# A change to a kernel

A Trainium2 kernel in raw Bass. Each change is traced through the code before it is run; then its result is given, and at the end why.

## The inputs

From the reference program:

~~~python
kernel_name = 'mk_gnn_preln_d4_gnn_r64_c71d2c'
~~~

The reference program's inputs, by name, type and shape:

~~~text
x: float32 [100000, 128]
src: int32 [50000]
dst: int32 [50000]
edge_attr_64: float32 [50000, 64]
edge_weight: float32 [50000]
L0_gnn_W1: float32 [320, 256]
L0_gnn_b1: float32 [256]
L0_gnn_W2: float32 [256, 128]
L0_gnn_b2: float32 [128]
L1_gnn_W: float32 [128, 128]
L1_gnn_b: float32 [128]
L2_gnn_W1: float32 [128, 512]
L2_gnn_b1: float32 [512]
L2_gnn_W2: float32 [512, 128]
L2_gnn_b2: float32 [128]
L3_gnn_W: float32 [128, 128]
L3_gnn_b: float32 [128]
~~~

## The kernel

This version passes the check below. Parts that the changes do not touch are left out, as marked.

~~~python
import concourse.bass as bass
from concourse import mybir
from contextlib import ExitStack
F32 = mybir.dt.float32
F32R = mybir.dt.float32r
I32 = mybir.dt.int32
ALU = mybir.AluOpType
ACT = mybir.ActivationFunctionType
AX = mybir.AxisListType
D = 128
N = 100000
E = 50000
NODE_TURNS = -(-N // 512)
# ... lines 14 to 24 left out
TILES = WINDOW // 128
# ... lines 26 to 31 left out
class Turn:
# ... lines 33 to 35 left out
    def slot(self, d=2):
        assert self.stride % d == 0
        return self.const % d
    def use(self, d=2):
        return self.const // d if self.i is None else i_times(self.i, self.stride // d) + self.const // d
# ... lines 41 to 52 left out
        def at(k):
            if i is None and not 0 <= const - k < part.count:
                return None
            return Turn(i, const - k, 0 if i is None else unroll)
# ... lines 57 to 64 left out
def wait_past(eng, sem, value):
    if not isinstance(value, int) or value > 0:
        eng.wait_ge(sem, value)
class Steps:
    def __init__(self, eng, sem, per_turn):
        self.eng, self.sem, self.per_turn, self.turn, self.done = eng, sem, per_turn, None, 0
    def begin(self, turn):
        self.turn, self.done = turn, 0
    def inc(self, instruction):
        self.done += 1
        instruction.then_inc(self.sem, 1)
    def wait(self):
        self.eng.wait_ge(self.sem, self.turn.n * self.per_turn + self.done)
    def end(self):
        assert self.done == self.per_turn, (self.done, self.per_turn)
def build(nc, x, src, dst, ea, ew, m1_w1, m1_b1, m1_w2, m1_b2, l1_w, l1_b, g_w1, g_b1, g_w2, g_b2, l3_w, l3_b, out):
    ctx = ExitStack()
    def sb(name, shape, dt=F32):
        return ctx.enter_context(nc.sbuf_tensor(name, shape, dt))
    def sem(name):
        return ctx.enter_context(nc.semaphore(name))
    def dram(name, shape, dt=F32):
        return nc.dram_tensor(name, shape, dt, kind="Internal").ap()
    with ctx:
# ... lines 89 to 136 left out
        win_w = sb("win_w", [128, NODE_TURNS, TILES])
# ... lines 138 to 157 left out
        dinv = sb("dinv", [128, 4 * NODE_TURNS])
        rows = sb("rows", [128, 2, 8, 128])
        xn = sb("xn", [128, 8, 128])
        xw = sb("xw", [128, 2, 4, 128])
# ... lines 162 to 171 left out
        stats = sb("stats", [128, 8, 6])
        mv = sb("mv", [128, 2, 8, 2])
        sd = sb("sd", [128, 2, 8])
        rstd = sb("rstd", [128, 2, 8])
        nmr = sb("nmr", [128, 2, 8])
        cnt = sb("cnt", [128, 4])
        off = sb("off", [128, 4])
        off2 = sb("off2", [128, 4])
        hTs, hTd = sb("hTs", [128, 512]), sb("hTd", [128, 512])
        eT = sb("eT", [64, 512])
        ehid = sb("ehid", [128, 2, 512])
        mout = sb("mout", [128, 2, 4, 128])
        dout = sb("dout", [128, 2, 4, DW])
        na = sb("na", [128, 4, 512])
        nb = sb("nb", [128, 4, 4 * DW])
        nt = sb("nt", [128, 4, 512])
        no = sb("no", [128, 4, 512])
        ntmp = sb("ntmp", [128, 2, 512])
        nT = sb("nT", [128, 2, 512])
        nhid = sb("nhid", [128, 4, 512])
        nstats = sb("nstats", [128, 4, 6])
        nmv = sb("nmv", [128, 2, 4, 2])
        nsd = sb("nsd", [128, 2, 8])
# ... lines 195 to 201 stand in the diff
        zero_ready = sem("zero_set")
        d1_row_ready = sem("d1_row_set")
        ready = sem("constants_ready")
        loads = sem("constants_loaded")
        pad_ready = sem("pad_index_set")
        lists_in = sem("lists_in")
        lists_float = sem("lists_float")
        lists_out = sem("lists_out")
        spare_set = sem("spare_group_set")
        tables = sem("tables_loaded")
        x1_set = sem("x1_set")
        dummies_set = sem("dummy_rows_set")
        targets_set = sem("d1_and_s3_set")
        gates = sem("pool_gates")
        sp_gates = sem("sp_gates")
        tables_f = sem("tables_float")
# ... lines 218 to 222 left out
        class Edge:
            def __init__(self, tag, norm=True, lead=False):
                self.gidx_ready = sem(f"{tag}_gidx_ready")
                self.loaded = [sem(f"{tag}_loaded{u}") for u in range(4)]
                self.gathered = self.loaded[0:2]
# ... lines 228 to 231 left out
                self.summed = sem(f"{tag}_summed")
# ... lines 233 to 237 left out
                if norm:
                    self.var_ready = sem(f"{tag}_var_ready")
                    self.sd_ready = sem(f"{tag}_sd_ready")
                    self.norm_ready = sem(f"{tag}_norm_ready")
                    self.xn_ready = sem(f"{tag}_xn_ready")
        node_loaded = [sem(f"node_loaded{u}") for u in range(4)]
        node_stored = [sem(f"node_stored{u}") for u in range(4)]
        class Flow:
# ... lines 246 to 250 left out
            def loaded(self, t):
                return self.loads_before + self.loads * (t.use(4) + 1)
            def slot_stored(self, t):
                return self.stores_before + self.stores * t.use(4)
        class Node(Flow):
            def __init__(self, tag, loads, stores, after, own):
                super().__init__(loads, stores, after)
                self.result = sem(f"{tag}_result")
                self.inputs_read = sem(f"{tag}_inputs_read") if "inputs" in own else self.result
# ... lines 260 to 265 left out
        mlp, wag, gc1, gc2, gra = Edge("mlp", lead=True), Edge("wag", lead=True), Edge("gc1", norm=False), Edge("gc2", norm=False), Edge("gra")
        n_x2 = Node("n_x2", 2, 3, None, ("inputs", "dve"))
        n_gcn = Node("n_gcn", 1, 2, n_x2, ("inputs", "turn"))
        n_x3 = Node("n_x3", 2, 1, n_gcn, ("dve",))
        n_out = Node("n_out", 2, 1, n_x3, ("turn", "dve"))
        class Windowed(Flow):
            def __init__(self, e, n, loads, stores, after):
                super().__init__(loads, stores, after)
                self.e, self.n = e, n
                self.gidx_ready, self.gathered = e.gidx_ready, e.loaded
                self.eq_ready, self.summed, self.sums_out = e.eq_ready, e.summed, e.out_ready
                self.result = n.result
        w_x2 = Windowed(wag, n_x2, 1, 2, None)
        w_gcn = Windowed(gc1, n_gcn, 1, 1, w_x2)
        w_x3 = Windowed(gc2, n_x3, 2, 1, w_gcn)
        w_out = Windowed(gra, n_out, 1, 1, w_x3)
        ea_loaded = [sem(f"ea_loaded{u}") for u in range(2)]
        turned = sem("mlp_turned")
        turned_out = sem("mlp_turned_out")
        hid_psum = sem("mlp_hidden")
        hid_out = sem("mlp_hidden_out")
        msg_psum = sem("mlp_messages")
        msg_high = sem("mlp_messages_high")
# ... lines 289 to 295 stand in the diff
        product = sem("window_product")
        bias_rows_zeroed = sem("bias_rows_zeroed")
        win_iotas = sem("window_iotas")
        below_steps = sem("edges_below_steps")
        window_lists_set = sem("window_lists_set")
        window_block_set = sem("window_blocks_set")
        counted = sem("edges_below_counted")
        counts_psum = sem("edges_below_summed")
        start_steps = sem("window_start_steps")
        blocks_out = sem("blocks_out")
        blocks_in = sem("window_blocks_gathered")
        win_psum = sem("window_tables_transposed")
        win_out = sem("window_tables_copied")
        xw_ready = sem("wag_weighted_rows")
        aggT_psum = sem("wag_sums_transposed")
        aggT_out = sem("wag_sums_copied")
        x2_ready = sem("x2_ready")
        x2_norm = sem("x2_norm_ready")
        x2_norm_steps = sem("x2_norm_steps")
        nsd_ready = sem("x2_sd_ready")
# ... lines 316 to 327 left out
        def row4(t):
            return t[:, :].rearrange("p (a f) -> p a f", a=1).to_broadcast([128, 4, 128])
        def each4(t, n):
            return t[:, bass.ds(n * 4, 4)].rearrange("p (s a) -> p s a", a=1).to_broadcast([128, 4, 128])
# ... lines 332 to 350 left out
        def rows4(t):
            return rows[:, :, :, :].rearrange("p u (v s) f -> p (u v) s f", s=4)[:, t.slot(4), :, :]
        def xn2(t):
            return xn[:, 4 * t.slot():4 * t.slot() + 4, :]
        def window_lists(buf):
            return buf[0:HALF, :, :].rearrange("g u f -> g (u f)")[:, 0:3 * WINDOW]
        def win(tab, t):
            return tab[:, bass.ds(t.n, 1), :].rearrange("p a s -> p (a s)")
        block = ctx.enter_context(nc.Block())
        @block.sync
        def _(sp):
# ... lines 362 to 372 left out
            consts += [(to[:, :], of.rearrange("(a n) -> a n", a=1).to_broadcast([128, 128]))
# ... lines 374 to 402 left out
            def load_idx_row(e, of, t):
                wait_past(sp, e.row_read, t.n - 1)
                sp.dma_start(idx_row[:, t.slot(), :], of[bass.ds(t.n * 512, 512)].rearrange("(a n) -> a n", a=1).to_broadcast([128, 512]))\
# ... lines 406 to 434 left out
            def node_io(flow, inputs_read, ins, outs, sums=None):
                def step(at):
                    new = at(0)
                    if new:
                        if sums and new.first():
                            sp.wait_ge(sums.scattered, 64 * EDGE_TURNS)
                        wait_past(sp, inputs_read, new.n - 3)
                        for of, buf in ins:
                            sp.dma_start(buf[:, new.slot(4), 0:4 * of.shape[1]], nodes(of, new.n)).then_inc(node_loaded[new.slot(4)], 16)
                    for to, buf, result, lag in outs:
                        old = at(lag)
                        if old:
                            sp.wait_ge(result, old.n + 1)
# ... lines 448 to 452 left out
            def stored(flow):
                def wait():
                    for u in range(4):
                        sp.wait_ge(node_stored[u], flow.stores_done)
                return wait
# ... lines 458 to 460 left out
            passes(sp, set_targets, [
                (x1_whole, node_io(w_x2, n_x2.inputs_read, [(x1, na)], [(x2, nt, x2_ready, 4), (h2, no, n_x2.result, 6)])),
                (stored(w_x2), node_io(w_gcn, n_gcn.inputs_read, [(h2, na)], [(z2, no, n_gcn.result, 6)])),
                (stored(w_gcn), node_io(w_x3, n_x3.result, [(z2, na), (x2, nb)], [(x3, no, n_x3.result, 4)])),
                (stored(w_x3), node_io(w_out, n_out.result, [(x3, na)], [(out, no, n_out.result, 4)])),
                (stored(w_out), None),
            ], [
                (row_slots_free(mlp), idx_rows(wag),
                 node_io(n_x2, n_x2.inputs_read, [(x1, na), (d1, nb)],
                         [(x2, nt, x2_ready, 4), (h2, no, n_x2.result, 4), (s2, no, n_x2.result, 4)], wag)),
                (row_slots_free(wag), idx_rows(gc1),
                 node_io(n_gcn, n_gcn.inputs_read, [(s2, na)], [(z2, no, n_gcn.result, 4), (t2, no, n_gcn.result, 4)], gc1)),
                (row_slots_free(gc1), idx_rows(gc2), node_io(n_x3, n_x3.result, [(x2, na), (t2, nb)], [(x3, no, n_x3.result, 4)], gc2)),
                (row_slots_free(gc2), idx_rows(gra), node_io(n_out, n_out.result, [(x3, na), (s3, nb)], [(out, no, n_out.result, 4)], gra)),
# ... lines 475 to 477 left out
        def _(pool):
# ... lines 479 to 503 left out
            def edge_step(e, of, tiles, rows_read, to, buf, lag, target_set):
                def step(at):
                    new, old = at(0), at(lag)
                    if new:
                        gate((e.gidx_ready, new.n + 1), (rows_read, new.n - 1))
                        for s in range(tiles):
                            pool.indirect_dma_start(rows[:, new.slot(), s, :], None, of,
                                                    bass.IndirectOffsetOnAxis(ap=gidx[:, new.slot(), s:s + 1], axis=0))\
                                .then_inc(e.gathered[new.slot()], 16)
# ... lines 513 to 523 left out
            def gather_window_blocks():
                gate((blocks_out, 64), (window_block_set, 2))
                for h, buf in enumerate((na, nt)):
# ... lines 527 to 533 left out
            step, lag = edge_step(mlp, x, 8, mlp.xn_ready, x1, mout, 5, [(x1_set, 32), (dummies_set, 80)])
            run(pool, Part(EDGE_TURNS, lag, step))
            def whole(flow):
                def wait():
                    for u in range(4):
                        gate((node_stored[u], flow.stores_done))
                return wait
            def gathers(w, of, rows_read):
                def step(at):
                    t = at(0)
                    gate((w.gidx_ready, t.n + 1), (rows_read, t.n - 3))
                    for s in range(TILES):
                        pool.indirect_dma_start(rows4(t)[:, s, :], None, of,
                                                bass.IndirectOffsetOnAxis(ap=wgidx[:, t.slot(4), s:s + 1], axis=0))\
                            .then_inc(w.gathered[t.slot(4)], 16)
# ... lines 549 to 553 left out
            passes(pool, nothing, [
                (x1_whole, gathers(w_x2, x1, wag.xn_ready)),
                (whole(w_x2), gathers(w_gcn, h2, split_ready)),
                (whole(w_gcn), gathers(w_x3, z2, gc2.summed)),
                (whole(w_x3), gathers(w_out, x3, gra.xn_ready)),
            ], [
                (x1_whole, batches(wag, x1, wag.xn_ready, d1, dout, [(targets_set, 32 * EDGE_TURNS)])),
# ... lines 561 to 565 left out
        def _(dve):
# ... lines 567 to 615 left out
            V.scalar_tensor_tensor(out=over[:, :], in0=block_f[:, :], scalar=float(BLOCK), in1=start[:, :, 1],
                                   op0=ALU.mult, op1=ALU.subtract).then_inc(start_steps, 1)
# ... lines 618 to 625 left out
            V.tensor_copy(d1_row[:, :, 0:D], l1b[:, :].rearrange("p (a f) -> p a f", a=1).to_broadcast([128, 8, D])).then_inc(d1_row_ready, 1)
# ... lines 627 to 639 left out
            for of, to in ((na, nb), (nt, no)):
# ... lines 641 to 643 left out
            for h in range(2):
                for tab in (win_src, win_dst, win_w):
# ... lines 646 to 653 left out
            def cols(t, n):
                return t[:, bass.ds(n * 4, 4)]
            def copy_cols(to, of):
                return V.tensor_scalar(to, of, 1.0, None, ALU.mult)
            def set_gidx(e, n, slot, tabs):
                for j, tab in enumerate(tabs):
                    ins = V.tensor_scalar(gidx[:, slot, 4 * j:4 * j + 4], cols(tab, n), float(N - 1), None, ALU.min)
                ins.then_inc(e.gidx_ready, 1)
            def set_next_gidx(e, new, tabs):
                wait_past(dve, e.gathered[1 - new.slot()], 64 * len(tabs) * (new.use() + new.slot()))
                set_gidx(e, new.n + 1, 1 - new.slot(), tabs)
            def row_stats(steps, count, rows_of, st, mean_var, between=None):
                for s in range(count):
                    steps.inc(V.bn_stats(st[:, s, :], rows_of(s)))
                steps.wait()
                between()
                for s in range(count):
                    ins = V.bn_aggr(mean_var[:, s, :], st[:, s, :])
                return ins
            def scale_and_bias(e, steps, t, count):
                dve.wait_ge(e.sd_ready, t.n + 1)
                steps.inc(V.reciprocal(rstd[:, t.slot(), 0:count], sd[:, t.slot(), 0:count]))
                steps.wait()
                V.scalar_tensor_tensor(out=nmr[:, t.slot(), 0:count], in0=mv[:, t.slot(), 0:count, 0], scalar=-1.0,
                                       in1=rstd[:, t.slot(), 0:count], op0=ALU.mult, op1=ALU.mult).then_inc(e.norm_ready, 1)
# ... lines 679 to 684 left out
            def leaders(steps, t):
                for s in range(4):
                    steps.inc(V.scalar_tensor_tensor(out=junk[:, s, :], in0=idx_row[:, t.slot(), :],
                                                     scalar=key[:, t.slot(), s:s + 1], in1=rank[:, s, :],
                                                     op0=ALU.is_equal, op1=ALU.mult, accum_out=cnt[:, s:s + 1]))
                steps.inc(V.tensor_tensor(off[:, :], dummy_f[:, :], key[:, t.slot(), :], ALU.subtract))
                steps.wait()
                steps.inc(V.scalar_tensor_tensor(out=off2[:, :], in0=cnt[:, :], scalar=LATER, in1=off[:, :], op0=ALU.is_ge, op1=ALU.mult))
                steps.wait()
# ... lines 694 to 697 left out
            def mlp_step(at):
# ... lines 699 to 705 left out
                if new:
                    steps.begin(new)
                    dve.wait_ge(mlp.gathered[new.slot()], 128 * (new.use() + 1))
                    row_stats(steps, 8, lambda s: rows[:, new.slot(), s, :], stats, mv[:, new.slot(), :, :],
                              lambda: t and lead_key(t)).then_inc(mlp.var_ready, 1)
                elif t:
                    lead_key(t)
                if t:
                    dve.wait_ge(mlp.row_loaded[t.slot()], 16 * (t.use() + 1))
                    wait_past(dve, mlp.summed, t.n - 1)
                    lead.wait()
                    equalities(t).then_inc(mlp.eq_ready, 1)
                if new:
                    scale_and_bias(mlp, steps, new, 8)
                    steps.end()
                if t:
# ... lines 722 to 725 left out
                    lead.end()
            def lead_key(t):
                lead.begin(t)
                lead.inc(copy_cols(key[:, t.slot(), :], cols(src_f, t.n)))
# ... lines 730 to 735 left out
            def wag_step(at):
                new, old = at(0), at(1)
                if new:
                    wsteps.begin(new)
                    set_next_gidx(wag, new, (src_f,))
                if old:
                    wlead.begin(old)
                    wait_past(dve, wag.scattered, 64 * (old.n - 1))
                    leaders(wlead, old).then_inc(wag.sidx_ready, 1)
                    wlead.inc(V.tensor_scalar(dout[:, old.slot(), :, D], cnt[:, :], 1.0, None, ALU.add))
                    dve.wait_ge(wag.sidx_ready, old.n + 1)
                    copy_cols(cols(leader, old.n), sidx[:, old.slot(), :]).then_inc(wag.row_read, 1)
                    wlead.end()
                if new:
                    dve.wait_ge(wag.gathered[new.slot()], 64 * (new.use() + 1))
                    row_stats(wsteps, 4, lambda s: rows[:, new.slot(), s, :], stats, mv[:, new.slot(), :, :],
                              lambda: wsteps.inc(copy_cols(key[:, new.slot(), :], cols(dst_f, new.n)))).then_inc(wag.var_ready, 1)
                if old:
                    wait_past(dve, aggT_psum, old.n)
                    dve.wait_ge(wag.xn_ready, old.n + 1)
                    V.tensor_tensor(xw[:, 0, :, :], xn[:, 0:4, :], each4(w_f, old.n), ALU.mult).then_inc(xw_ready, 1)
                if new:
                    dve.wait_ge(wag.row_loaded[new.slot()], 16 * (new.use() + 1))
                    wait_past(dve, wag.summed, new.n - 1)
                    wsteps.wait()
                    equalities(new).then_inc(wag.eq_ready, 1)
                    scale_and_bias(wag, wsteps, new, 4)
                    wsteps.end()
            wsteps = Steps(dve, wag.dve, 4 + 1 + 1)
            wlead = Steps(dve, wag.dve_lead, 6 + 1)
            xsteps = Steps(dve, n_x2.dve, 4)
            xsteps2 = Steps(dve, x2_norm_steps, 3)
            def x2_step(at):
                new, old = at(0), at(1)
                if new:
                    s, s4 = new.slot(), new.slot(4)
                    xsteps.begin(new)
                    dve.wait_ge(node_loaded[s4], n_x2.loaded(new))
                    wait_past(dve, node_stored[s4], n_x2.slot_stored(new))
                    V.tensor_tensor(by4(nt[:, s4, :]), by4(na[:, s4, :]), by4(nb[:, s4, :])[:, :, 0:D], ALU.add)\
                        .then_inc(x2_ready, 1)
                    dve.wait_ge(x2_ready, new.n + 1)
                    row_stats(xsteps, 4, lambda k: nt[:, s4, 128 * k:128 * k + 128], nstats, nmv[:, s, :, :],
                              lambda: V.tensor_copy(degree[:, s, :], by4(nb[:, s4, :])[:, :, D])).then_inc(n_x2.inputs_read, 1)
                    xsteps.end()
                if old:
                    x2_scale(old)
            def x2_scale(t):
                s = t.slot()
                xsteps2.begin(t)
                dve.wait_ge(nsd_ready, t.n + 1)
                wait_past(dve, n_x2.result, t.n - 1)
                xsteps2.inc(V.reciprocal(nrsd[:, s, :], nsd[:, s, :]))
                xsteps2.wait()
                xsteps2.inc(V.tensor_tensor(nrstd[:, s, :], nrsd[:, s, 0:4], nrsd[:, s, 4:8], ALU.mult))
                xsteps2.inc(copy_cols(cols(dinv, t.n), nrsd[:, s, 4:8]))
                xsteps2.wait()
                V.scalar_tensor_tensor(out=nnmr[:, s, :], in0=nmv[:, s, :, 0], scalar=-1.0, in1=nrstd[:, s, :],
                                       op0=ALU.mult, op1=ALU.mult).then_inc(x2_norm, 1)
                xsteps2.end()
            def plain_edges(e, norm):
                psteps = Steps(dve, e.dve, 1 + (5 if norm else 0))
                def step(at):
                    t, old = at(0), at(1)
                    if old:
                        wait_past(dve, e.scattered, 64 * (old.n - 1))
                        copy_cols(sidx[:, old.slot(), :], cols(leader, old.n)).then_inc(e.sidx_ready, 1)
                    if not t:
                        return
                    def keys():
                        psteps.inc(copy_cols(key[:, t.slot(), :], cols(dst_f, t.n)))
                    psteps.begin(t)
                    set_next_gidx(e, t, (src_f,))
                    if norm:
                        dve.wait_ge(e.gathered[t.slot()], 64 * (t.use() + 1))
                        row_stats(psteps, 4, lambda s: rows[:, t.slot(), s, :], stats, mv[:, t.slot(), :, :], keys).then_inc(e.var_ready, 1)
                    else:
                        keys()
                    dve.wait_ge(e.row_loaded[t.slot()], 16 * (t.use() + 1))
                    wait_past(dve, e.summed, t.n - 1)
                    psteps.wait()
                    equalities(t).then_inc(e.eq_ready, 1)
                    if norm:
                        scale_and_bias(e, psteps, t, 4)
                    dve.wait_ge(e.eq_ready, t.n + 1)
                    dve.sem_inc(e.row_read, 1)
                    psteps.end()
                return Part(EDGE_TURNS, 1, step)
            def gcn_step(at):
                new, mid, old = at(0), at(1), at(2)
                if new:
# ... lines 827 to 829 left out
                    V.tensor_tensor(by4(nt[:, s4, :]), by4(na[:, s4, :]), each4(dinv, new.n), ALU.mult)\
                        .then_inc(n_gcn.inputs_read, 1)
# ... lines 832 to 835 left out
            def z2_out(flow, t):
# ... lines 837 to 839 left out
                V.tensor_tensor(by4(no[:, s4, :]), by4(bank[5][:, :]), each4(dinv, t.n), ALU.mult).then_inc(n_gcn.result, 1)
# ... lines 841 to 846 left out
            def x3_step(at):
                t, s4 = at(0), at(0).slot(4)
                x3steps.begin(t)
                dve.wait_ge(node_loaded[s4], n_x3.loaded(t))
                x3steps.inc(V.tensor_tensor(by4(ntmp[:, 0, :]), by4(nb[:, s4, 0:512]), each4(dinv, t.n), ALU.mult))
                x3steps.wait()
                x3steps.inc(V.tensor_tensor(by4(ntmp[:, 1, :]), by4(ntmp[:, 0, :]), row4(gb2), ALU.add))
                x3steps.wait()
                wait_past(dve, node_stored[s4], n_x3.slot_stored(t))
                V.scalar_tensor_tensor(out=no[:, s4, :], in0=ntmp[:, 1, :], scalar=0.0, in1=na[:, s4, :],
                                       op0=ALU.max, op1=ALU.add).then_inc(n_x3.result, 1)
                x3steps.end()
            osteps = Steps(dve, n_out.dve, 1)
            def out_step(at):
                t = at(1)
                if t:
                    s4 = t.slot(4)
                    osteps.begin(t)
                    dve.wait_ge(n_out.product, t.n + 1)
                    osteps.inc(V.tensor_tensor(by4(ntmp[:, 0, :]), by4(bank[1][:, :]), row4(l3b), ALU.add))
                    osteps.wait()
                    wait_past(dve, node_stored[s4], n_out.slot_stored(t))
                    V.scalar_tensor_tensor(out=no[:, s4, :], in0=ntmp[:, 0, :], scalar=0.0, in1=na[:, s4, :],
                                           op0=ALU.max, op1=ALU.add).then_inc(n_out.result, 1)
                    osteps.end()
# ... lines 872 to 878 left out
            def window_gidx(w, n, slot):
                V.tensor_scalar(wgidx[:, slot, :], win_src[:, bass.ds(n, 1), :].rearrange("p a s -> p (a s)"), float(N - 1), None, ALU.min)\
                    .then_inc(w.gidx_ready, 1)
            def next_window_gidx(w, t):
                slot = (t.slot(4) + 3) % 4
                wait_past(dve, w.gathered[slot], 16 * TILES * (t.use(4) + (t.slot(4) > 0)))
                window_gidx(w, t.n + 3, slot)
            def one_hot(w, t):
                wait_past(dve, w.summed, t.n - 1)
                for s in range(TILES):
                    ins = V.tensor_scalar(eq[:, t.slot(), s, :].bitcast(F32R), node_no[:, :], win(win_key, t)[:, s:s + 1], None, ALU.is_equal)
                ins.then_inc(w.eq_ready, 1)
            def window_stats(w, steps, t):
                dve.wait_ge(w.gathered[t.slot(4)], 16 * TILES * (t.use(4) + 1))
                row_stats(steps, TILES, lambda s: rows4(t)[:, s, :], stats, mv[:, t.slot(), :, :],
                          lambda: next_window_gidx(w, t)).then_inc(w.e.var_ready, 1)
# ... lines 895 to 915 stand in the diff
                    dve.wait_ge(node_loaded[s4], w_x2.loaded(four))
# ... lines 917 to 926 stand in the diff
                    if at(0):
                        next_window_gidx(w, at(0))
                    if at(eq_lag):
                        one_hot(w, at(eq_lag))
                    node_last(at)
                return Part(NODE_TURNS, lag, step)
            def w_gcn_first(at):
                if at(6):
                    z2_out(w_gcn, at(6))
                if at(5):
                    hidden_half(at(5))
                if at(1):
                    t = at(1)
                    split.begin(t)
                    dve.wait_ge(w_gcn.gathered[t.slot(4)], 16 * TILES * (t.use(4) + 1))
                    wait_past(dve, gc1.summed, t.n - 1)
                    split.inc(V.tensor_scalar(high[:, t.slot(), 0:TILES, :].bitcast(F32R), rows4(t)[:, 0:TILES, :], 1.0, None, ALU.mult))
                    split.wait()
                    V.tensor_tensor(low[:, t.slot(), 0:TILES, :].bitcast(F32R), rows4(t)[:, 0:TILES, :], high[:, t.slot(), 0:TILES, :], ALU.subtract)\
                        .then_inc(split_ready, 1)
                    split.end()
            split = Steps(dve, split_steps, 1)
            gsteps = Steps(dve, gc1.dve, 1)
            def w_gcn_last(at):
                t = at(3)
                if t:
                    s4 = t.slot(4)
                    gsteps.begin(t)
                    dve.wait_ge(gc1.summed, t.n + 1)
                    dve.wait_ge(node_loaded[s4], w_gcn.loaded(t))
                    gsteps.inc(V.tensor_tensor(ntmp[:, t.slot(), :], na[:, s4, :], bank[6 + t.slot()][:, :], ALU.add))
                    gsteps.wait()
                    V.tensor_tensor(by4(nt[:, s4, :]), by4(ntmp[:, t.slot(), :]), each4(dinv, t.n), ALU.mult).then_inc(n_gcn.inputs_read, 1)
                    gsteps.end()
            w3steps = Steps(dve, n_x3.dve, 1)
            def w_x3_last(at):
                t = at(2)
                if t:
                    s4 = t.slot(4)
                    dve.wait_ge(gc2.summed, t.n + 1)
                    dve.wait_ge(node_loaded[s4], w_x3.loaded(t))
                    copy_cols(dinv_x3[:, s4, :], cols(dinv, t.n))
# ... lines 969 to 971 left out
                if t:
                    scaled, biased = nT[:, t.slot(), :], nhid[:, t.slot(), :]
                    s4 = t.slot(4)
                    w3steps.begin(t)
                    dve.wait_ge(gc2.out_ready, t.n + 1)
                    wait_past(dve, n_x3.result, t.n - 1)
                    w3steps.inc(V.tensor_tensor(by4(biased), by4(scaled), row4(gb2), ALU.add))
                    w3steps.wait()
                    wait_past(dve, node_stored[s4], w_x3.slot_stored(t))
                    V.scalar_tensor_tensor(out=no[:, s4, :], in0=biased, scalar=0.0, in1=nb[:, s4, 0:512],
                                           op0=ALU.max, op1=ALU.add).then_inc(n_x3.result, 1)
                    w3steps.end()
            w4steps = Steps(dve, gra.dve, TILES)
            w4steps2 = Steps(dve, gra_scale_steps, 1)
            def w_out_step(at):
                new, one, two, four = at(0), at(1), at(2), at(4)
                if one:
                    w4steps2.begin(one)
                    scale_and_bias(gra, w4steps2, one, TILES)
                    w4steps2.end()
                if new:
                    w4steps.begin(new)
                    window_stats(w_out, w4steps, new)
                    w4steps.end()
                if two:
                    one_hot(w_out, two)
                    dve.wait_ge(gra.xn_ready, two.n + 1)
                    V.tensor_tensor(low[:, two.slot(), 0:TILES, :].bitcast(F32R), xn2(two)[:, 0:TILES, :],
                                    high[:, two.slot(), 0:TILES, :], ALU.subtract).then_inc(out_split, 1)
                if four:
                    s4 = four.slot(4)
                    dve.wait_ge(node_loaded[s4], w_out.loaded(four))
                    dve.wait_ge(n_out.product, four.n + 1)
                    wait_past(dve, node_stored[s4], w_out.slot_stored(four))
                    V.scalar_tensor_tensor(out=no[:, s4, :], in0=bank[2 + four.slot()][:, :], scalar=0.0, in1=na[:, s4, :],
                                           op0=ALU.max, op1=ALU.add).then_inc(n_out.result, 1)
            x1_whole = lambda: dve.wait_ge(mlp.scattered, 64 * EDGE_TURNS)
            passes(dve, nothing, [
                (start_windows(w_x2, x1_whole), Part(NODE_TURNS, 5, w_x2_step)),
# ... lines 1011 to 1013 left out
            ], [
                (sums_landed(mlp, wag), Part(EDGE_TURNS, 1, wag_step), Part(NODE_TURNS, 1, x2_step)),
                (sums_landed(wag, gc1), plain_edges(gc1, False), Part(NODE_TURNS, 2, gcn_step)),
# ... lines 1017 to 1020 left out
        def _(act):
            S = nc.scalar
# ... lines 1023 to 1027 left out
            def root(e, t, count):
                act.wait_ge(e.var_ready, t.n + 1)
                S.activation(sd[:, t.slot(), 0:count], mv[:, t.slot(), 0:count, 1], ACT.Sqrt, bias=eps_c[:, :]).then_inc(e.sd_ready, 1)
            def normalise(e, t, count, func, to=xn, of=None):
                of = rows[:, t.slot(), :, :] if of is None else of
                act.wait_ge(e.norm_ready, t.n + 1)
                for s in range(count):
                    ins = S.activation(to[:, s, :], of[:, s, :], func, bias=nmr[:, t.slot(), s:s + 1],
                                       scale=rstd[:, t.slot(), s:s + 1])
                ins.then_inc(e.xn_ready, 1)
            def sums_out(e, t, of, to):
                act.wait_ge(e.summed, t.n + 1)
                wait_past(act, e.scattered, 64 * (t.n - 1))
                S.activation(to[:, t.slot(), :, 0:D], by4(of[:, :]), ACT.Copy).then_inc(e.out_ready, 1)
            def mlp_step(at):
                if at(3):
                    act.wait_ge(msg_psum, at(3).n + 1)
                    wait_past(act, mlp.summed, at(3).n - 1)
                    S.activation(high[:, at(3).slot(), :, :].bitcast(F32R), by4(bank[5][:, :]), ACT.Copy).then_inc(msg_high, 1)
                if at(0):
                    root(mlp, at(0), 8)
                if at(2):
                    for c in range(2):
                        act.wait_ge(hid_psum, 2 * at(2).n + c + 1)
                        S.activation(ehid[:, c, :], bank[3 + c][:, :], ACT.Relu, bias=b1c[:, c:c + 1]).then_inc(hid_out, 1)
                if at(1):
                    for j, (to, of, func) in enumerate(((hTs, bank[0], ACT.Relu), (hTd, bank[1], ACT.Relu), (eT, bank[2], ACT.Copy))):
                        act.wait_ge(turned, 3 * at(1).n + j + 1)
                        p = 64 if j == 2 else 128
                        S.activation(to[:, :], of[0:p, :], func).then_inc(turned_out, 1)
# ... lines 1058 to 1062 left out
            def wag_step(at):
                if at(0):
                    root(wag, at(0), 4)
                if at(1):
                    act.wait_ge(aggT_psum, at(1).n + 1)
                    S.activation(hTs[:, :], bank[0][:, :], ACT.Copy).then_inc(aggT_out, 1)
                if at(0):
                    wait_past(act, xw_ready, at(0).n)
                    normalise(wag, at(0), 4, ACT.Relu)
                if at(1):
                    sums_out(wag, at(1), bank[1], dout)
            def h2_step(at):
                if at(0):
                    x2_roots(at(0))
                if at(1):
                    h2_out(n_x2, at(1))
            def x2_roots(t):
                s = t.slot()
                act.wait_ge(n_x2.inputs_read, t.n + 1)
                S.activation(nsd[:, s, 0:4], nmv[:, s, :, 1], ACT.Sqrt, bias=eps_c[:, :])
                S.activation(nsd[:, s, 4:8], degree[:, s, :], ACT.Sqrt, bias=1.0).then_inc(nsd_ready, 1)
            def h2_out(flow, t):
                s, s4 = t.slot(), t.slot(4)
                act.wait_ge(x2_norm, t.n + 1)
                wait_past(act, node_stored[s4], flow.slot_stored(t))
                for k in range(4):
                    f = slice(128 * k, 128 * k + 128)
                    ins = S.activation(no[:, s4, f], nt[:, s4, f], ACT.Relu, bias=nnmr[:, s, k:k + 1], scale=nrstd[:, s, k:k + 1])
                ins.then_inc(n_x2.result, 1)
            def plain_out(e):
                return lambda at: at(0) and sums_out(e, at(0), bank[6 + at(0).slot()], mout)
            def gcn_step(at):
                t = at(0)
                act.wait_ge(n_gcn.turned, t.n + 1)
                S.activation(nT[:, 0, :], bank[0][:, :], ACT.Copy).then_inc(n_gcn.turned_out, 1)
                hidden_half(t)
            def hidden_half(t):
                for c in range(2):
                    act.wait_ge(ghid_psum, 4 * t.n + c + 1)
                    S.activation(nhid[:, c, :], bank[1 + c][:, :], ACT.Relu, bias=gb1[:, c:c + 1]).then_inc(ghid_act, 1)
            def gra_step(at):
                if at(0):
                    root(gra, at(0), 4)
                    wait_past(act, gra.summed, at(0).n)
                    normalise(gra, at(0), 4, ACT.Relu)
                if at(1):
                    sums_out(gra, at(1), bank[6], mout)
            def out_step(at):
                t = at(0)
                act.wait_ge(n_out.turned, t.n + 1)
                S.activation(nT[:, t.slot(), :], bank[0][:, :], ACT.Copy).then_inc(n_out.turned_out, 1)
            def sumsT_out(w, t):
# ... lines 1115 to 1134 stand in the diff
                if at(6):
                    h2_out(w_x2, at(6))
            def w_gcn_step(at):
                if at(5):
                    hidden_half(at(5))
                if at(4):
                    act.wait_ge(n_gcn.turned, at(4).n + 1)
                    S.activation(nT[:, at(4).slot(), :], bank[0][:, :], ACT.Copy).then_inc(n_gcn.turned_out, 1)
            def w_x3_step(at):
                t = at(3)
                if t:
                    act.wait_ge(own_added, t.n + 1)
                    wait_past(act, n_x3.result, t.n - 1)
                    for k in range(4):
                        f = slice(128 * k, 128 * k + 128)
                        ins = S.activation(nT[:, t.slot(), f], ntmp[:, t.slot(), f], ACT.Copy, scale=dinv_x3[:, t.slot(4), k:k + 1])
                    ins.then_inc(gc2.out_ready, 1)
            def w_out_step(at):
# ... lines 1153 to 1156 left out
                if at(1):
                    wait_past(act, gra.summed, at(1).n - 1)
                    for s in range(TILES):
                        if s == 0:
                            act.wait_ge(gra.norm_ready, at(1).n + 1)
                        for to in (high[:, at(1).slot(), s, :].bitcast(F32R), xn2(at(1))[:, s, :]):
                            ins = S.activation(to, rows4(at(1))[:, s, :], ACT.Relu, bias=nmr[:, at(1).slot(), s:s + 1],
                                               scale=rstd[:, at(1).slot(), s:s + 1])
                    ins.then_inc(gra.xn_ready, 1)
# ... lines 1166 to 1181 left out
        def _(pe):
# ... lines 1183 to 1224 left out
            def mlp_step(at):
# ... lines 1226 to 1234 left out
                if t1:
                    pe.wait_ge(ea_loaded[t1.slot()], 16 * (t1.use() + (2 if last_turn(t1) else 1)))
                    pe.wait_ge(mlp.xn_ready, t1.n + 1)
# ... lines 1238 to 1243 left out
                if t4:
# ... lines 1245 to 1247 left out
                    split_sums(bank[6], t4, 4).then_inc(mlp.summed, 1)
# ... lines 1249 to 1258 left out
            def wag_step(at):
                t = at(0)
                if t:
                    pe.wait_ge(xw_ready, t.n + 1)
                    pe.wait_ge(wag.eq_ready, t.n + 1)
                    wait_past(pe, aggT_out, t.n)
                    for s in range(4):
                        ins = T.matmul(bank[0][:, :], xw[:, 0, s, :], eq[:, t.slot(), s, :], start=(s == 0), stop=(s == 3))
                    ins.then_inc(aggT_psum, 1)
                    pe.wait_ge(aggT_out, t.n + 1)
                    wait_past(pe, wag.out_ready, t.n)
# ... lines 1270 to 1272 left out
                    ins.then_inc(wag.summed, 1)
            def plain_sums(e):
                def step(at):
                    t = at(0)
                    if t:
                        pe.wait_ge(e.gathered[t.slot()], 64 * (t.use() + 1))
                        pe.wait_ge(e.eq_ready, t.n + 1)
                        wait_past(pe, e.out_ready, t.n - 1)
                        batch_sums(bank[6 + t.slot()], lambda s: rows[:, t.slot(), s, :], t.slot()).then_inc(e.summed, 1)
                return step
            def gcn_step(at):
                new, old = at(0), at(1)
                if new:
                    pe.wait_ge(n_gcn.inputs_read, new.n + 1)
                    wait_past(pe, n_gcn.turned_out, new.n)
                    turn_rows(bank[0], lambda s: nt[:, new.slot(4), 128 * s:128 * s + 128]).then_inc(n_gcn.turned, 1)
# ... lines 1289 to 1293 left out
            def second_product(t):
                pe.wait_ge(ghid_act, 2 * t.n + 2)
                pe.wait_ge(ghid_dve, 2 * t.n + 2)
                wait_past(pe, n_gcn.result, t.n)
# ... lines 1298 to 1305 left out
            def gra_step(at):
                t = at(0)
                if t:
                    pe.wait_ge(gra.xn_ready, t.n + 1)
                    pe.wait_ge(gra.eq_ready, t.n + 1)
                    wait_past(pe, gra.out_ready, t.n)
                    batch_sums(bank[6], lambda s: xn[:, s, :], t.slot()).then_inc(gra.summed, 1)
            def out_step(at):
# ... lines 1314 to 1318 left out
                if old:
                    pe.wait_ge(n_out.turned_out, old.n + 1)
                    wait_past(pe, n_out.result, old.n)
# ... lines 1322 to 1325 left out
            def product_of(t, weight, bias, done):
                for s in range(4):
                    f = slice(128 * s, 128 * s + 128)
                    T.matmul(bank[2 + t.slot()][:, f], nT[:, t.slot(), f], weight[:, :], start=True, stop=False)
# ... lines 1330 to 1336 left out
            def w_x2_step(at):
                t = at(2)
                if t:
                    pe.wait_ge(wag.eq_ready, t.n + 1)
                    pe.wait_ge(xw_ready, t.n + 1)
                    sumsT(w_x2, t, xw[:, t.slot(), :, :])
# ... lines 1343 to 1346 left out
                    ins.then_inc(w_x2.summed, 1)
                if at(3):
                    pe.wait_ge(w_x2.sums_out, at(3).n + 1)
                    wait_past(pe, n_x2.inputs_read, at(3).n - 1)
                    product_of(at(3), l1wT, 0, product)
            def sums(to, t):
                for q in range(4):
                    f = slice(128 * q, 128 * q + 128)
                    for s in range(TILES):
                        ins = T.matmul(to[:, f], eq[:, t.slot(), s, f], rows4(t)[:, s, :], start=(s == 0), stop=(s == TILES - 1))
                return ins
            def w_gcn_step(at):
# ... lines 1359 to 1362 left out
                if at(2):
# ... lines 1364 to 1366 left out
                    wait_past(pe, n_gcn.inputs_read, t.n - 1)
                    split_sums(bank[6 + t.slot()], t, TILES).then_inc(gc1.summed, 1)
                if at(4):
                    t = at(4)
                    pe.wait_ge(n_gcn.inputs_read, t.n + 1)
                    wait_past(pe, n_gcn.turned_out, t.n)
                    turn_rows(bank[0], lambda s: nt[:, t.slot(4), 128 * s:128 * s + 128]).then_inc(n_gcn.turned, 1)
                if at(5):
                    second_product(at(5))
            def w_x3_step(at):
                if at(1):
                    t = at(1)
                    pe.wait_ge(gc2.eq_ready, t.n + 1)
                    pe.wait_ge(w_x3.gathered[t.slot(4)], 16 * TILES * (t.use(4) + 1))
                    wait_past(pe, own_added, t.n - 1)
                    sums(bank[6 + t.slot()], t).then_inc(gc2.summed, 1)
            def w_out_step(at):
                t = at(2)
                if t:
# ... lines 1386 to 1391 left out
                    ins.then_inc(gra.summed, 1)
                if at(3):
                    pe.wait_ge(w_out.sums_out, at(3).n + 1)
                    wait_past(pe, n_out.result, at(3).n - 1)
# ... lines 1396 to 1428 left out
~~~

## The check

Each version is built for the chip and then run in the instruction-level simulator with its race detector on. The run must end, and the outputs must be finite and agree with the reference within bounds. A version can fail by a data race, a semaphore race, a deadlock, NaN or inf, wrong values, a read of memory that it has not written, or a refusal by the build. The simulator fills memory that was never written with NaN and refuses most reads of bytes that still belong to an earlier tile.

## Change 1, to the kernel above

~~~diff
--- before.py
+++ after.py
@@ -195,7 +195,6 @@
         nrsd = sb("nrsd", [128, 2, 8])
         nrstd = sb("nrstd", [128, 2, 4])
         nnmr = sb("nnmr", [128, 2, 4])
-        wcol = sb("wcol", [128, 2, TILES])
         dinv_x3 = sb("dinv_x3", [128, 4, 4])
         degree = sb("degree", [128, 2, 4])
         bank = [ctx.enter_context(nc.psum_tensor(f"bank{i}", [128, 512], F32)) for i in range(8)]
@@ -289,7 +288,6 @@
         msg_split = sem("mlp_messages_split")
         split_steps = sem("gcn_split_steps")
         split_ready = sem("gcn_rows_split")
-        weights_set = sem("window_weights_set")
         out_split = sem("out_rows_split")
         own_added = sem("x3_own_rows_added")
         gra_scale_steps = sem("gra_scale_steps")
@@ -895,21 +893,27 @@
             w1steps = Steps(dve, wag.dve, TILES)
             w1steps2 = Steps(dve, wag.dve_lead, 1)
             def w_x2_step(at):
-                new, one, two, four = at(0), at(1), at(2), at(4)
+                new, one, two, four, five = at(0), at(1), at(2), at(4), at(5)
                 if one:
+                    s = one.slot()
                     w1steps2.begin(one)
-                    scale_and_bias(wag, w1steps2, one, TILES)
+                    dve.wait_ge(wag.sd_ready, one.n + 1)
+                    w1steps2.inc(V.reciprocal(rstd[:, s, 0:TILES], sd[:, s, 0:TILES]))
+                if five:
+                    s5 = five.slot()
+                    xsteps2.begin(five)
+                    dve.wait_ge(nsd_ready, five.n + 1)
+                    xsteps2.inc(V.reciprocal(nrsd[:, s5, :], nsd[:, s5, :]))
+                if one:
+                    w1steps2.wait()
+                    V.scalar_tensor_tensor(out=nmr[:, s, 0:TILES], in0=mv[:, s, 0:TILES, 0], scalar=-1.0, in1=rstd[:, s, 0:TILES],
+                                           op0=ALU.mult, op1=ALU.mult).then_inc(wag.norm_ready, 1)
                     w1steps2.end()
-                if new:
-                    w1steps.begin(new)
-                    window_stats(w_x2, w1steps, new)
-                    w1steps.end()
-                if two:
-                    one_hot(w_x2, two)
-                    wait_past(dve, xw_ready, two.n - 1)
-                    V.tensor_scalar(wcol[:, two.slot(), 0:TILES], win(win_w, two), 1.0, None, ALU.mult).then_inc(weights_set, 1)
-                if at(5):
-                    x2_scale(at(5))
+                if five:
+                    xsteps2.wait()
+                    wait_past(dve, n_x2.result, five.n - 1)
+                    xsteps2.inc(V.tensor_tensor(nrstd[:, s5, :], nrsd[:, s5, 0:4], nrsd[:, s5, 4:8], ALU.mult))
+                    xsteps2.inc(copy_cols(cols(dinv, five.n), nrsd[:, s5, 4:8]))
                 if four:
                     s, s4 = four.slot(), four.slot(4)
                     xsteps.begin(four)
@@ -917,10 +921,39 @@
                     dve.wait_ge(product, four.n + 1)
                     wait_past(dve, node_stored[s4], w_x2.slot_stored(four))
                     V.tensor_tensor(nt[:, s4, :], na[:, s4, :], bank[2 + s][:, :], ALU.add).then_inc(x2_ready, 1)
+                if five:
+                    xsteps2.wait()
+                    V.scalar_tensor_tensor(out=nnmr[:, s5, :], in0=nmv[:, s5, :, 0], scalar=-1.0, in1=nrstd[:, s5, :],
+                                           op0=ALU.mult, op1=ALU.mult).then_inc(x2_norm, 1)
+                    xsteps2.end()
+                if new:
+                    w1steps.begin(new)
+                    dve.wait_ge(w_x2.gathered[new.slot(4)], 16 * TILES * (new.use(4) + 1))
+                    for k in range(TILES):
+                        w1steps.inc(V.bn_stats(stats[:, k, :], rows4(new)[:, k, :]))
+                if four:
                     dve.wait_ge(x2_ready, four.n + 1)
-                    row_stats(xsteps, 4, lambda k: nt[:, s4, 128 * k:128 * k + 128], nstats, nmv[:, s, :, :],
-                              lambda: V.tensor_copy(degree[:, s, :], bank[4 + s4][:, 0:8].rearrange("p (q a) -> p q a", a=2)[:, :, 0])).then_inc(n_x2.inputs_read, 1)
+                    for k in range(4):
+                        xsteps.inc(V.bn_stats(nstats[:, k, :], nt[:, s4, 128 * k:128 * k + 128]))
+                if new:
+                    w1steps.wait()
+                    next_window_gidx(w_x2, new)
+                    for k in range(TILES):
+                        ins = V.bn_aggr(mv[:, new.slot(), k, :], stats[:, k, :])
+                    ins.then_inc(wag.var_ready, 1)
+                    w1steps.end()
+                if four:
+                    xsteps.wait()
+                    V.tensor_copy(degree[:, s, :], bank[4 + s4][:, 0:8].rearrange("p (q a) -> p q a", a=2)[:, :, 0])
+                    for k in range(4):
+                        ins = V.bn_aggr(nmv[:, s, k, :], nstats[:, k, :])
+                    ins.then_inc(n_x2.inputs_read, 1)
                     xsteps.end()
+                if two:
+                    one_hot(w_x2, two)
+                    dve.wait_ge(wag.xn_ready, two.n + 1)
+                    weight = win(win_w, two).rearrange("p (s a) -> p s a", a=1).to_broadcast([128, TILES, 128])
+                    V.tensor_tensor(xw[:, two.slot(), 0:TILES, :], xn2(two)[:, 0:TILES, :], weight, ALU.mult).then_inc(xw_ready, 1)
             def plain_windows(w, node_first, node_last, lag, eq_lag=0):
                 def step(at):
                     node_first(at)
@@ -1115,20 +1148,12 @@
                 act.wait_ge(w.summed, t.n + 1)
                 S.activation(nT[:, t.slot(), :], bank[t.slot()][:, :], ACT.Copy).then_inc(w.sums_out, 1)
             def w_x2_step(at):
+                if at(5):
+                    x2_roots(at(5))
                 if at(3):
                     sumsT_out(w_x2, at(3))
                 if at(0):
                     root(wag, at(0), TILES)
-                if at(5):
-                    x2_roots(at(5))
-                if at(2):
-                    t = at(2)
-                    act.wait_ge(weights_set, t.n + 1)
-                    act.wait_ge(wag.xn_ready, t.n + 1)
-                    wait_past(act, wag.summed, t.n - 1)
-                    for s in range(TILES):
-                        ins = S.activation(xw[:, t.slot(), s, :], xn2(t)[:, s, :], ACT.Copy, scale=wcol[:, t.slot(), s:s + 1])
-                    ins.then_inc(xw_ready, 1)
                 if at(1):
                     wait_past(act, xw_ready, at(1).n - 1)
                     normalise(wag, at(1), TILES, ACT.Relu, xn2(at(1)), rows4(at(1)))
~~~

### Trace

1. Hunks in order.
- Allocations: `wcol` (SBUF) and `weights_set` (semaphore) go away.
- DVE `w_x2_step`: `scale_and_bias`, `x2_scale`, `window_stats` and `row_stats` are written out inline and interleaved over turns `new, one, two, four, five`. They touch `rstd, nmr, mv, stats, nrsd, nrstd, nnmr, nmv, nstats, degree, dinv, nt`, banks 2-3 and 4-7.
- DVE also takes over the `xw` write from ACT, with a broadcast of `win_w`, and waits on `wag.xn_ready`.
- ACT `w_x2_step`: `x2_roots(at(5))` moves to the front. The `xw` block goes, with its waits on `weights_set`, `wag.xn_ready` and `wag.summed`.

2. Removed names. The printed users of `wcol` and `weights_set` are exactly the removed lines. The left-out lines cannot be searched, so a user there stays unseen.

3. Python locals. `s = one.slot()` is used again in the second `if one`, before `if four` sets `s = four.slot()`. After that, `degree[:, s, :]` and `nmv[:, s, k, :]` want four's slot. The new loops use `k`, so they do not overwrite `s`. `s4` is set in the first `if four` and `s5` in the first `if five`. When only `five` exists in the epilogue, only `s5` is read.

4. Step counts. `w1steps2` expects 1 and receives the reciprocal. `w1steps` expects TILES and receives TILES `bn_stats`. `xsteps` expects 4 and receives four. `xsteps2` expects 3: reciprocal, `nrstd` product, `dinv` copy. Its waits fall at `3n+1` and `3n+3`. At five = 0 these are 1 and 3, at five = 1 they are 4 and 6. All `end()` assertions agree.

5. Does a DVE read of a fresh DVE result lack a wait? The Trainium skill says on the Vector engine that the drain alone does not make a same-engine read-after-write safe, so each pair matters.
- `rstd` to `nmr`: `w1steps2.wait()` stands between.
- `nrsd` to `nrstd`: `xsteps2.wait()` at 3n+1.
- `nrstd` to `nnmr`: the second `xsteps2.wait()`.
- `nt` to `bn_stats`: `dve.wait_ge(x2_ready, four.n + 1)`.
- `stats` to `bn_aggr`: `w1steps.wait()`; `nstats` likewise `xsteps.wait()`.
- `mv` of turn one, written a step earlier: `wag.sd_ready` comes after ACT waited `var_ready`. `nmv` of five: `nsd_ready` follows `n_x2.inputs_read`.
No pair is left bare.

6. Could `nrsd` be overwritten too early, since its reciprocal now precedes the wait on `n_x2.result`? Slot five%2 was last read by the `nrstd` product and `dinv` copy of five-2, both counted and waited at `3(five-2)+3`. ACT does not read `nrsd` in `h2_out`; it reads `nrstd` and `nnmr`. Those are written after `wait_past(dve, n_x2.result, five.n - 1)`. For five = 6 that means result 5, so turns 0 to 4 are through, including the earlier user 4.

7. `rstd` and `nmr` against ACT `normalise`. Slot one%2 was read by `normalise(one-2)`, in ACT step one-1. `root(one)` is in ACT step one, later on that queue, which the skill's PSUM page describes as strict FIFO for ScalarE. `sd_ready >= one+1` therefore covers it. Moving `x2_roots` does not disturb that pair.

8. The `xw` write on DVE, turn t = two. Previous reader of slot t%2 is the PE's `sumsT` of t-2. ACT's removed wait was `wag.summed >= t-1`. Does anything replace it? `one_hot(w_x2, two)` begins with `wait_past(dve, w.summed, t.n - 1)`, and `Windowed` sets `self.summed` to `e.summed`, which is `wag.summed`. At t = 2 it demands 1, so turn 0 is summed. It stands directly before the product on the DVE queue.

9. Source `xn2(two)`: `wag.xn_ready >= two.n+1` guards the read. The overwrite by `normalise(two+2)` waits `xw_ready >= two+1`, now incremented by the very instruction that reads `xn`. `win_w` is [128, NODE_TURNS, TILES], filled in setup. The old line read it on the same engine through the same `win(win_w, two)`.

10. Operand legality of that product: output [128, TILES, 128], `xn2` the same, weight [128, TILES] split to [128, TILES, 1] and broadcast, as `each4` builds its operand. All are fp32 SBUF starting at partition 0, so the two-quadrant hazard of the Vector page does not arise. The old ACT write and the DVE write in `wag_step` were also plain F32, so the PE reads the same type. `degree` and the `nt` sum each take one PSUM input.

11. Transitive order lost by moving `xw_ready` off ACT. Formerly `xw_ready(t)` followed `sumsT_out(t-1)` on ACT, which showed that the bank was free. Now the PE writes `bank[t.slot()]` for t, presumably inside the left-out `sumsT`. Is `sumsT_out(t-2)` done? PE step k has t = k-2. In step k-1 the PE waited `w_x2.sums_out >= at(3).n + 1` with at(3) = k-4 = t-2. That closes the bank without the old path. `nT` slot t%2: product(t-2) is issued in PE step t+1 and summed(t) in step t+2. MATMULs complete in program order, so `sumsT_out`'s wait on `summed` covers it.

12. PSUM banks 4-7. DVE reads `bank[4 + s4]` of four = k-4 after `product >= k-3`, issued after that turn's sums. The counts for k-2 use another bank of the four. Bank reuse comes at turn k, in PE step k+2. In step k+1 its product wait is `n_x2.inputs_read >= (k-2)-1`, so turn k-4 is through. Bank 2+s is released by the same count, which the final `bn_aggr` raises.

13. Deadlock, middle step k = 10. DVE waits:
- `sd_ready` turn 9: ACT step 9.
- `nsd_ready` turn 5: ACT step 10, now its first action, needing `inputs_read` 5 from DVE step 9.
- `n_x2.result` through turn 3: ACT step 9.
- `product` turn 6: PE step 9, needing `xw_ready` 7 (DVE 9), `sums_out` 6 (ACT 9).
- `xn_ready` turn 8: ACT step 9, needing `norm_ready` 8 (DVE 9) and `xw_ready` through 6 (DVE 8).
ACT step 9 ends with `h2_out(3)`, needing `x2_norm` 3 from DVE 8. ACT step 10's `root(10)` comes after `x2_roots`, so DVE's later `var_ready` 10 is not needed early. No cycle.

14. SP and Pool. `nt` slot of turn 6 needs the stores of turn 2: x2 at SP step 6, h2 at SP step 8, with `n_x2.result` of 2 from ACT step 8. Pool's gather for 10 needs `gidx_ready` set in DVE step 7 and `xn_ready` 7. Neither looks forward. First trips: step 0 runs only `new`, step 1 adds `one`, step 2 `two`; at step 4 `product` 0 comes from PE step 3. In the last trip only `five` runs, with `nsd_ready` 196 from ACT's first action.

15. Remaining reuse: `nmv` and `degree` of slot four%2 were read by `x2_roots(four-2)`, and `nsd_ready` for five = four-1 has been waited earlier in the same step. `nnmr(four-2)` ran a step earlier on DVE, and `dve.wait_ge(x2_ready, four.n + 1)` stands between it and the `bn_aggr` of four. `wgidx` keeps the wait on `w.gathered[slot]` inside `next_window_gidx`.

16. Weighing: the values computed are the same products and statistics, reordered. The riskiest new access is the DVE write of `xw`, closed by `wait_past(dve, w.summed, t.n - 1)` in `one_hot`. Next is the early wait on `nsd_ready`, closed by `x2_roots(at(5))` standing first on ACT. The residual doubt is a left-out use of a removed name or an unseen wait. The forecast is a pass.

Verdict before the run: it passes the check (chance of passing: 88 in 100).

### Result

The version passed the check.

## Why change 1 passed

A near version deadlocked:

~~~text
DeadlockException: Deadlock detected!
simulate(): machine quiescent with 12 timeline(s) still parked — deadlock:
  Core 0: DVE waits for ACT, ACT waits for DVE.
  The program has branches, so an instruction said to be still to come may never run.
  Core 0: DVE is stuck at I-5053 (Reciprocal, kernel.py:906): x2_sd_ready (Sem251) is 0 and must be >= 1. ACT I-9453 (Activation, kernel.py:1116) would add 1, but comes 2 instructions after I-9450, where ACT is stuck; 27 more instructions would add to it.
[cut]
~~~

From that version to this one:

~~~diff
--- before.py
+++ after.py
@@ -1149,10 +1149,10 @@
                 S.activation(nT[:, t.slot(), :], bank[t.slot()][:, :], ACT.Copy).then_inc(w.sums_out, 1)
             def w_x2_step(at):
+                if at(5):
+                    x2_roots(at(5))
                 if at(3):
                     sumsT_out(w_x2, at(3))
                 if at(0):
                     root(wag, at(0), TILES)
-                if at(5):
-                    x2_roots(at(5))
                 if at(1):
                     wait_past(act, xw_ready, at(1).n - 1)
~~~

The place most likely to break is the new DVE order in `w_x2_step`. For turn `five`, DVE now runs `dve.wait_ge(nsd_ready, five.n + 1)` before it raises `wag.var_ready` for turn `new` of the same step. ACT must therefore produce `nsd_ready` without first needing that `var_ready`. The line that keeps it right is `x2_roots(at(5))`, moved to the head of ACT's `w_x2_step`, ahead of `root(wag, at(0), TILES)`, whose first line is `act.wait_ge(e.var_ready, t.n + 1)`.

The near version differs only there, with `x2_roots` after `root`. Its message has DVE at the Reciprocal, `x2_sd_ready` 0 and needing 1: step 5, with five = 0 and new = 5. ACT is stuck at I-9450, before I-9453, which would add the 1. I-9450 is likely `root` for turn 5, waiting for `var_ready` 6, which DVE raises only after the Reciprocal; the message does not print ACT's own wait.

In the kernel before the change the same ACT order was safe, because DVE ran `window_stats(w_x2, w1steps, new)`, which raises `var_ready`, before `x2_scale(at(5))`. The rule is in the code: each engine's printed order must let the other's wait be met. What a chip would do was not run.

The trace in hindsight. The forecast was right. Step 13 decided it: "ACT step 10's `root(10)` comes after `x2_roots`, so DVE's later `var_ready` 10 is not needed early" is exactly the order that the near version lacks. At its step 5, DVE needs `nsd_ready` 1 while ACT likely needs `var_ready` 6. Step 2 left open a use of `wcol` or `weights_set` in lines left out; the pass settles that no such use breaks the build or the run. Step 11 guessed that `sumsT` writes `bank[t.slot()]` ("presumably"), and step 12 took the use of banks 4-7 for the counts from left-out lines; the pass shows no race there in the simulator and settles nothing about the chip.

To carry over. When a wait is moved earlier on one engine, list the increments that engine now makes only after it, and check that the engine feeding the wait does not wait for any of them before it sends its signal.
